# A change to a kernel

A Trainium2 kernel in raw Bass. Each change is traced through the code before it is run; then its result is given, and at the end why.

## The inputs

The reference program's inputs, by name, type and shape:

~~~text
x: float32 [4, 256, 128]
ctx_1024: float32 [4, 1601, 128]
mask_Bx1xSxS2_if1: int32 [4, 1, 256, 1601]
L0_xattn_Wqkv: float32 [384, 128]
L0_xattn_Wout: float32 [128, 128]
L0_xattn_b_out: float32 [128]
L0_xattn_Wgate: float32 [128, 128]
L0_xattn_b_gate: float32 [128]
L0_xattn_gamma: float32 [128]
L0_xattn_beta: float32 [128]
L0_ffn_weight: float32 [128, 128]
L0_ffn_aux_weight1: float32 [128, 128]
L0_ffn_aux_weight2: float32 [128, 128]
L0_ffn_bias: float32 [128]
L1_xattn_wq: float32 [128, 128]
L1_xattn_bq: float32 [128]
L1_xattn_wk: float32 [128, 128]
L1_xattn_bk: float32 [128]
L1_xattn_wv: float32 [128, 128]
L1_xattn_bv: float32 [128]
L1_xattn_wo: float32 [128, 128]
L1_xattn_bo: float32 [128]
L1_ffn_gate_W: float32 [128, 8]
L1_ffn_gate_b: float32 [8]
L1_ffn_expert_W: float32 [8, 128, 128]
L1_ffn_expert_b: float32 [8, 128]
~~~

## The kernel

This version passes the check below. Parts that the changes do not touch are left out, as marked.

~~~python
from contextlib import ExitStack, contextmanager
import concourse.bass as bass
from concourse import mybir
import numpy as np
NB, SQ, SK, D = 4, 256, 1601, 128
H, HD = 16, 8
E = 8
NT = NB * SQ
TS = 124
KT = (SK + TS - 1) // TS
LAST = SK - TS * (KT - 1)
ROWS = SK // KT
# ... lines 13 to 24 left out
VC = HD + 1
# ... lines 26 to 32 left out
AX = mybir.AxisListType
# ... lines 34 to 36 left out
MASK_PIECES = [(c, k, min(k + SK // 2 + 1, SK)) for c in range(2) for k in (0, SK // 2 + 1)]
# ... lines 38 to 40 left out
def stage(nc, G, carried=()):
    used = list(carried)
    def sem(name):
        used.append(nc.alloc_semaphore(name=f"{name}_again"))
        return used[-1]
    G["sem"] = sem
# ... lines 47 to 49 left out
CHUNKS = [(0, 1), (1, 5), (5, 9), (9, KT)]
NC = len(CHUNKS)
CHUNK_KEYS = [(TS * t0, min(TS * t1, SK)) for t0, t1 in CHUNKS]
LOW, HIGH = 6, 7
EPS = 1e-5
KEY_STEPS = [1 + (t1 - t0 + 1) // 2 for t0, t1 in CHUNKS]
COLUMNS = ("b_out", "b_gate", "b_ffn", "bq", "bk", "bv", "bo")
class SideBanks:
# ... lines 58 to 60 left out
    def fill(self, bank, *what):
        self.fillings[bank] += 1
        self.number[(bank, *what)] = self.fillings[bank]
        return self.fillings[bank]
    def of(self, bank, *what):
        return self.number[(bank, *what)]
# ... lines 67 to 73 stand in the diff
        return None
    for at, (b, n) in first.items():
        if slot - at in KEY_OFFSETS[:KEY_STEPS[n]]:
            return b, n, KEY_OFFSETS.index(slot - at)
# ... lines 78 to 87 stand in the diff
def looks_of(j):
    first = sum(sum(LOOKS[i]) for i in LOOKS if i < j)
    ahead, after = LOOKS.get(j, (0, 0))
    return range(first, first + ahead), range(first + ahead, first + ahead + after)
def gate_at(j, slot):
# ... lines 93 to 96 left out
    return steps.index(slot - base) if slot - base in steps else None
CENTRE_EXPERTS_AT = (NB, 24)
def expert_at(j, slot):
    steps = (8, 10, 22, 24, 26, 29)
    return steps.index(slot) if j > NB and slot in steps else None
def main_path(nc, G):
# ... lines 103 to 105 left out
    with ExitStack() as ctx:
        def sb(name, shape, dt=F32):
            return ctx.enter_context(nc.sbuf_tensor(name, shape, dt))
        sems = []
        def sem(name):
            sems.append(nc.alloc_semaphore(name=name))
            return sems[-1]
# ... lines 113 to 124 left out
        x, xn, att = sb("x", [128, NT]), sb("xn", [128, NT]), sb("att", [128, NT])
# ... lines 126 to 148 left out
        tok, ct, cn = sb("ctx_tokens", [128, KT, D]), sb("ctx_turned", [128, SK]), sb("ctx_normed", [128, SK])
        stats, mv = sb("row_stats", [128, KT, 6]), sb("mean_var", [128, KT, 2])
        rs, rs_t, rs_row = sb("rstd", [128, 2, KT]), sb("rstd_turned", [KT, TS]), sb("rstd_rows", [128, KT])
        KW = max(k1 - k0 for k0, k1 in CHUNK_KEYS)
        ka, kb, k1 = sb("k0", [128, 2, KW]), sb("k0_swapped", [128, KW]), sb("k1", [128, 2, KW])
        kp0, kp1 = sb("k0_parts", [128, 2, 3, KW], BF16), sb("k1_parts", [128, 2, 3, KW], BF16)
        v1s = sb("v1", [128, 2, 4, H, VC])
# ... lines 156 to 167 left out
        side = SideBanks()
        made, seen = ({bank: sem(f"side{bank}_{what}") for bank in (LOW, HIGH)} for what in ("filled", "read"))
        (x_in, xrest_in, xtok_in, xtok_rest_in, w0_in, centre_in, beta_in, ident_in, wk1_in, cols_in, q_tab_in, pick_in, gaps_set, zero_rows, late_in, expert_in, r_out, r_in, rt_in, tok_all_in,
         v0_out, q0_out, q_in, k1_in, v1_in, shift_in, mask_in, out_sem) = (sem(n) for n in (
            "x_in", "x_rest_in", "x_tok_in", "x_tok_rest_in", "w0_in", "centre_in", "beta_in", "ident_in", "wk1_in", "cols_in", "q_tab_in", "pick_in", "gaps_set", "zero_rows", "late_in",
            "expert_in", "r_out", "r_in", "rt_in", "tok_all_in", "v0_out", "q0_out", "q_in", "k1_in", "v1_in", "shift_in", "mask_in", "out_sem"))
        tok_in, ct_in = ([sem(f"{a}_in{n}") for n in range(NC)] for a in ("tok", "ct"))
        table_in, bias_in = ([sem(f"{a}_in{n}") for n in range(3)] for a in ("table", "bias"))
        k_in = [sem(f"k_in{n}") for n in range(NC)]
        k0_out, k1_out, v1_out = ([sem(f"{a}_out{s}") for s in range(2)] for a in ("k0", "k1", "v1"))
        (ones_set, power_set, stats_set, values_set, x_stats, x_aggr, x_var, x_pow, spread, qa_ps, qa_scaled, xq_ready, rot_a, rot_b,
         q_full, q_hi, q_rest, q_mid, q_lo, plus, w_scaled) = (sem(n) for n in (
            "ones_set", "power_set", "stats_set", "values_set", "x_stats", "x_aggr", "x_var", "x_pow", "x_spread", "qa_ps", "qa_scaled",
            "xq_ready", "q_cosd", "q_sind", "q_full", "q_hi", "q_rest", "q_mid", "q_lo", "residual_added", "w_scaled"))
        (bn_done, aggr_done, var_done, rs_ready, cn_ready, r_spread, k0_full, hi0, rest0, mid0, lo0, rest1, mid1, lo1) = (sem(n) for n in (
            "bn_done", "aggr_done", "var_done", "rs_ready", "cn_ready", "r_spread", "k0_full", "hi0", "rest0", "mid0", "lo0",
            "rest1", "mid1", "lo1"))
        (scores_ready, probs_ready, probs_used, sums_copied, mask_seen, zeroed, den_ready, den_below, den_inside, batch_done,
         all_inside, checked) = (sem(n) for n in (
            "scores_ready", "probs_ready", "probs_used", "sums_copied", "mask_seen", "zeroed", "den_ready", "den_below", "den_inside",
            "batch_done", "all_inside", "checked"))
        (resid, sq_ready, post_pow, o_diff, gated, q1_hi, q1_rest, q1_mid, q1_lo, bz_summed, folds, gate_exp, gate_step,
# ... lines 190 to 195 stand in the diff
        QL = 16 * len(TERMS)
        N_LATE, N_EXPERT = 8, 5
        GATE_STEPS = 18
        block = ctx.enter_context(nc.Block())
        def chunk_before(b, n, back):
            return divmod(NC * b + n - back, NC)
        def rows_of(t):
            return LAST if t == KT - 1 else TS
        def columns(b):
            return slice(b * SQ, (b + 1) * SQ)
        def last_values(n):
            return (HIGH, LOW)[KEY_STEPS[n] - 2], n
        @block.tensor
        def _(pe):
            def fill(bank, *what):
                n = side.fill(bank, *what)
                if n > 1:
                    pe.wait_ge(seen[bank], n - 1)
# ... lines 214 to 230 left out
            def spread_rstd(bank, n):
                for t in range(*CHUNKS[n]):
                    r = rows_of(t)
                    at = TS * (t - CHUNKS[n][0])
                    last = pe.matmul(ps[:, bank, at:at + r], rs[0:r, 0, t:t + 1].broadcast_to((r, 128)), ident[0:r, 0:r],
                                     start=True, stop=True)
                return last
# ... lines 238 to 264 left out
            def turn_rstd(b):
                pe.wait_ge(rt_in, 16 * b)
                fill(HIGH, "rstd", b)
                pe.transpose(ps[0:TS, HIGH, 0:KT], rs_t[:], ident[0:KT, 0:KT]).then_inc(made[HIGH], 1)
            def keys(b, n, k):
                (t0, t1), (k_0, k_1) = CHUNKS[n], CHUNK_KEYS[n]
                w = k_1 - k_0
                if k == 0:
                    pe.wait_ge(cn_ready, NC * b + n + 1)
                    fill(LOW, "k0", b, n)
                    pe.matmul(ps[:, LOW, 0:w], w0c[:, 2, :], cn[:, k_0:k_1], start=True, stop=True).then_inc(made[LOW], 1)
                    fill(HIGH, "k1", b, n)
                    pe.matmul(ps[:, HIGH, 0:w], wk1[:], ct[:, k_0:k_1], start=True, stop=True).then_inc(made[HIGH], 1)
                else:
                    bank, tiles = (HIGH, LOW)[k - 1], range(t0 + 2 * (k - 1), min(t0 + 2 * k, t1))
                    fill(bank, "v", b, n)
                    for i, t in enumerate(tiles):
                        r = rows_of(t)
                        last = pe.matmul(ps[0:r, bank, 2 * D * i:2 * D * i + 2 * D], ct[:, TS * t:TS * t + r],
                                         wvv.rearrange("p l d -> p (l d)"), start=True, stop=True)
                    last.then_inc(made[bank], 1)
            def sample(j, c):
                if c == 0:
                    pe.wait_ge(q_in, QL * (j + 1))
                    if j < NB:
# ... lines 290 to 307 stand in the diff
                last.then_inc(made[LOW], 1)
            def scores(u):
                j, t, g = u // UB, u % UB // NG, u % NG
                bias, n = j < NB, [t0 for t0, _ in CHUNKS].index(t) if t in [t0 for t0, _ in CHUNKS] else None
                width = rows_of(t)
                at = slice(TS * t, TS * t + width)
# ... lines 314 to 460 left out
            def beside(j, slot):
# ... lines 462 to 485 left out
                if expert_at(j, slot) is not None:
                    experts(j - 5, expert_at(j, slot))
            centre_weights()
            pe.wait_ge(ident_in, 16)
            pe.wait_ge(rs_ready, 1)
            spread_rstd(4, 0).then_inc(r_spread, 1)
# ... lines 492 to 495 left out
            pe.wait_ge(wk1_in, 32)
            for k in range(KEY_STEPS[0]):
# ... lines 498 to 515 stand in the diff
                          start=True, stop=True, skip_group_check=True)
            for u in range(0, NJ * UB, 2):
# ... lines 518 to 533 left out
            fill(HIGH, "least")
            pe.transpose(ps[0:1, HIGH, 0:128], least[:], ident[:]).then_inc(made[HIGH], 1)
        @block.sync
# ... lines 537 to 547 stand in the diff
                sp.dma_start(tok[ROWS:ROWS + 1, 0:SK - KT * ROWS, :], G["ctx"][b:b + 1, KT * ROWS:SK]).then_inc(tok_all_in, 16)
            def load_turned(b):
                bank, n = last_values(NC - 1)
                sp.wait_ge(made[bank], side.of(bank, "v", b - 1, n))
                for n in range(NC):
                    load_turned_chunk(b, n)
            def load_turned_chunk(b, n):
                k_0, k_1 = CHUNK_KEYS[n]
                sp.dma_start(ct[:, k_0:k_1], G["ctx_t"][b, :, k_0:k_1]).then_inc(ct_in[n], 16)
            def store_rstd(b):
                sp.wait_ge(rs_ready, b + 3)
                sp.dma_start(G["r_dram"][b].rearrange("(p t) -> p t", t=KT), rs_row[0:TS, :]).then_inc(r_out, 16)
            def load_rstd(b):
                sp.wait_ge(r_out, 16 * b)
                sp.wait_ge(made[LOW], side.of(LOW, "k0", b - 1, NC - 1))
                sp.dma_start(cn[:], G["r_dram"][b:b + 1, 0:SK].broadcast_to((128, SK))).then_inc(r_in, 16)
            def load_rstd_tiles(b):
                sp.wait_ge(r_out, 16 * b)
# ... lines 566 to 592 stand in the diff
                else:
                    sp.wait_ge(q1_lo, j - NB + 1)
# ... lines 595 to 597 left out
                for r, (part, _) in enumerate(TERMS):
                    sp.dma_start(qst[r::HD, j % 2, :, :], qp[:, part, columns(j % NB)]).then_inc(q_in, 16)
            def load_second(j):
                b = j - NB
                if b == 0:
                    for s in range(2):
                        for out in (k1_out, v1_out):
                            sp.wait_ge(out[s], 16 * NB * NC // 2)
                    sp.wait_ge(v0_out, 16 * NB)
# ... lines 607 to 612 left out
                sp.dma_start(v[:, j % 2], G["v_dram"][1, b]).then_inc(v1_in, 16)
            def load_shift(j):
                sp.wait_ge(seen[LOW], side.of(LOW, "maxima", j))
                for half in range(2):
                    row = HALF * half + SHIFT_ROW
                    sp.dma_start(qst[row:row + 1, j % 2, :, :], shift[H8 * half:H8 * half + H8, :]).then_inc(shift_in, 16)
# ... lines 619 to 628 left out
            def load_tables(n):
                k_0, k_1 = CHUNK_KEYS[n] if n < 2 else (CHUNK_KEYS[2][0], SK)
                for dst, src in ((k_cos, "k_cos"), (k_sin, "k_sin")):
                    sp.dma_start(dst[:, k_0:k_1], G[src][:, k_0:k_1]).then_inc(table_in[n], 16)
            def load_bias(n):
                t0, t1 = ((0, 1), (1, 5), (5, KT))[n]
                sp.dma_start(G["bias_w"][:, TS * t0:TS * t1], G["bias_k"][:, TS * t0:TS * t1]).then_inc(bias_in[n], 16)
                sp.dma_start(G["bias_g"][:, t0:t1, :], G["bias_q"][:, t0:t1, :]).then_inc(bias_in[n], 16)
            load_tokens(0)
            sp.dma_start(xtok[:, 0:2, :], G["x_tok"][:, 0:2, :]).then_inc(xtok_in, 16)
# ... lines 639 to 700 stand in the diff
                    load_shift(j + 1)
                    if j + 2 < NB:
                        load_rstd(j + 2)
                        load_turned(j + 2)
                else:
# ... lines 706 to 712 left out
                    load_shift(j + 1)
# ... lines 714 to 716 left out
            for s in range(2):
                sp.wait_ge(k0_out[s], 16 * NB * NC // 2)
        @block.gpsimd
        def _(pool):
            def look_at_mask(i):
# ... lines 722 to 724 left out
                pool.dma_start(mask_q[:, 0:k_1 - k_0], G["mask"][b, 128 * c:128 * c + 128, k_0:k_1]).then_inc(mask_in, 16)
            def norm_context(b, n):
                k_0, k_1 = CHUNK_KEYS[n]
                pool.wait_ge(ct_in[n], 16 * (b + 1))
                pool.wait_ge(r_in, 16 * b)
                pool.tensor_tensor(cn[:, k_0:k_1], cn[:, k_0:k_1], ct[:, k_0:k_1], ALU.mult).then_inc(cn_ready, 1)
            def power_of(t0, t1):
                pool.wait_ge(var_done, 1 if t0 == 0 else 2 if t1 < KT else 3)
                pool.tensor_tensor(rs[0:TS, 0, t0:t1], rs[0:TS, 0, t0:t1], power[0:TS, t0:t1], ALU.pow).then_inc(rs_ready, 1)
            def power_of_rows(b):
                pool.wait_ge(var_done, b + 3)
                pool.tensor_tensor(rs_row[0:TS, :], rs_row[0:TS, :], power[0:TS, 0:KT], ALU.pow).then_inc(rs_ready, 1)
            def x_power(n, t0, t1):
                pool.wait_ge(x_var, 2 * n + 2)
                pool.tensor_tensor(rab[:, t0:t1, :].rearrange("p t a -> p (t a)"), rab[:, t0:t1, :].rearrange("p t a -> p (t a)"),
                                   power[:, 0:2 * (t1 - t0)], ALU.pow).then_inc(x_pow, 1)
            def parts(b, n):
                c, s = NC * b + n, n % 2
                w = CHUNK_KEYS[n][1] - CHUNK_KEYS[n][0]
                pool.wait_ge(seen[HIGH], side.of(HIGH, "k1", b, n))
                pool.tensor_tensor(k1[:, s, 0:w], k1[:, s, 0:w], kp1[:, s, 0, 0:w], ALU.subtract).then_inc(rest1, 1)
                pool.wait_ge(seen[LOW], side.of(LOW, "k0", b, n))
                pool.tensor_tensor(ka[:, s, 0:w], ka[:, s, 0:w], kb[:, 0:w], ALU.add).then_inc(k0_full, 1)
                pool.wait_ge(hi0, c + 1)
                pool.tensor_tensor(ka[:, s, 0:w], ka[:, s, 0:w], kp0[:, s, 0, 0:w], ALU.subtract).then_inc(rest0, 1)
                pool.wait_ge(mid1, c + 1)
# ... lines 751 to 756 stand in the diff
                else:
                    pool.wait_ge(e_var, k - 2 * NB + 1)
                pool.tensor_tensor(prs[:], prs[:], power[:, 0:TT], ALU.pow).then_inc(post_pow, 1)
            def query_parts(b):
                cols = columns(b)
                pool.wait_ge(q1_hi, b + 1)
                pool.tensor_tensor(ph[:], ph[:], qp[:, 0, cols], ALU.subtract).then_inc(q1_rest, 1)
                pool.wait_ge(q1_mid, b + 1)
# ... lines 765 to 770 stand in the diff
            power_of(*CHUNKS[0])
# ... lines 772 to 806 stand in the diff
                        post_power(2 * (j - 1) + k)
                    query_parts(j - 1)
# ... lines 809 to 817 left out
        def _(act):
# ... lines 819 to 838 left out
            def second_keys(b, n):
                c, s = NC * b + n, n % 2
                w = CHUNK_KEYS[n][1] - CHUNK_KEYS[n][0]
                if c == 0:
                    act.wait_ge(cols_in, 16)
                if c >= 2:
                    act.wait_ge(lo1, c - 1)
                    act.wait_ge(k1_out[s], 16 * (c // 2))
                act.wait_ge(made[HIGH], side.of(HIGH, "k1", b, n))
                act.activation(k1[:, s, 0:w], ps[:, HIGH, 0:w], ACT.Identity, bias=col["bk"])
                act.activation(kp1[:, s, 0, 0:w], ps[:, HIGH, 0:w], ACT.Identity, bias=col["bk"]).then_inc(seen[HIGH], 1)
# ... lines 850 to 854 left out
            def high_of_first(n):
                w = CHUNK_KEYS[n][1] - CHUNK_KEYS[n][0]
                act.wait_ge(k0_full, n + 1)
                act.activation(kp0[:, n, 0, 0:w], ka[:, n, 0:w], ACT.Copy).then_inc(hi0, 1)
            def middle_of_first(n):
                w = CHUNK_KEYS[n][1] - CHUNK_KEYS[n][0]
                act.wait_ge(rest0, n + 1)
                act.activation(kp0[:, n, 1, 0:w], ka[:, n, 0:w], ACT.Copy).then_inc(mid0, 1)
# ... lines 863 to 870 left out
            def place_first_queries(part):
                for r in range(len(TERMS)):
                    if TERMS[r][0] == part:
                        act.dma_start(qst[r::HD, 0, :, :], qp[:, part, columns(0)]).then_inc(q_in, 16)
# ... lines 875 to 884 left out
            act.preload_act_table(ACT.Exp)
            act.wait_ge(made[LOW], side.of(LOW, "weights"))
# ... lines 887 to 906 stand in the diff
                j, i = u // UB, u % UB
                for lag, part in ((2, second_keys), (6, middle_of_second)):
# ... lines 909 to 917 stand in the diff
                if expert_at(j, i - 7) == 1:
                    gate_exps(j - 5)
# ... lines 920 to 926 left out
        def _(dve):
            def half(n):
                return slice(512 * n, 512 * n + 512)
            def x_deviations(t0, t1):
                dve.wait_ge(xtok_in if t0 == 0 else xtok_rest_in, 16)
                for t in range(t0, t1):
                    dve.bn_stats(xst[:, t, :], xtok[:, t, :]).then_inc(x_stats, 1)
                dve.wait_ge(x_stats, t1)
                for t in range(t0, t1):
                    dve.bn_aggr(xmv[:, t, :], xst[:, t, :]).then_inc(x_aggr, 1)
                dve.wait_ge(x_aggr, t1)
                dve.tensor_scalar(rab[:, t0:t1, 0], xmv[:, t0:t1, 1], EPS, None, ALU.add).then_inc(x_var, 1)
                dve.tensor_scalar(rab[:, t0:t1, 1], xmv[:, t0:t1, 1], 1.0 + EPS, EPS * EPS, ALU.mult, ALU.add).then_inc(x_var, 1)
            def turn_first_queries():
# ... lines 941 to 944 left out
                dve.tensor_copy(num[:], ps[:, 3, 0:SQ]).then_inc(qa_scaled, 1)
# ... lines 946 to 988 left out
            def norm_x(k):
                cols = slice(512 * k, 512 * k + 512)
                dve.wait_ge(made[HIGH], side.of(HIGH, "xn", k))
                dve.tensor_copy(xn[:, cols], ps[:, HIGH, :]).then_inc(seen[HIGH], 1)
                dve.wait_ge(seen[HIGH], side.of(HIGH, "xn", k))
                dve.wait_ge(made[LOW], side.of(LOW, "xn", k))
                dve.tensor_tensor(xn[:, cols], xn[:, cols], ps[:, LOW, :], ALU.mult).then_inc(seen[LOW], 1)
            def token_stats(n):
                t0, t1 = CHUNKS[n]
                dve.wait_ge(tok_in[n], 32 if t1 == KT else 16)
                for t in range(t0, t1):
                    r = rows_of(t)
                    dve.bn_stats(stats[0:r, t, :], tok[0:r, t, :]).then_inc(bn_done, 1)
                dve.wait_ge(bn_done, t1)
# ... lines 1003 to 1005 left out
            def deviations(t0, t1):
                dve.wait_ge(aggr_done, t1)
                dve.tensor_scalar(rs[0:TS, 0, t0:t1], mv[0:TS, t0:t1, 1], EPS, None, ALU.add).then_inc(var_done, 1)
            def row_deviations(b):
                dve.wait_ge(tok_all_in, 32 * b)
                for t in range(KT):
                    r = ROWS + (t < SK - KT * ROWS)
                    dve.bn_stats(stats[0:r, t, :], tok[0:r, t, :]).then_inc(bn_done, 1)
                dve.wait_ge(bn_done, KT * (b + 1))
                for t in range(KT):
                    r = ROWS + (t < SK - KT * ROWS)
# ... lines 1017 to 1019 left out
                    dve.wait_ge(r_out, 16 * (b - 1))
                dve.tensor_scalar(rs_row[0:TS, :], mv[0:TS, :, 1], EPS, None, ALU.add).then_inc(var_done, 1)
# ... lines 1022 to 1028 stand in the diff
                dve.wait_ge(made[HIGH], side.of(HIGH, "rstd", b))
                dve.tensor_copy(rs[0:TS, b % 2, :], ps[0:TS, HIGH, 0:KT]).then_inc(seen[HIGH], 1)
                dve.wait_ge(seen[HIGH], side.of(HIGH, "rstd", b))
            def rotate_keys(b, n):
                c, s = NC * b + n, n % 2
                k_0, k_1 = CHUNK_KEYS[n]
                w = k_1 - k_0
                dve.wait_ge(table_in[min(n, 2)], 32)
                if c >= 2:
                    dve.wait_ge(lo0, max(c - 1, 2))
                dve.wait_ge(made[LOW], side.of(LOW, "k0", b, n))
                dve.scalar_tensor_tensor(out=ka[:, s, 0:w], in0=ps[:, LOW, 0:w], scalar=beta_cols[:, 2:3], in1=k_cos[:, k_0:k_1],
                                         op0=ALU.add, op1=ALU.mult)
                if c:
                    dve.wait_ge(k0_full, c)
                for to in range(0, 128, 32):
                    at = to ^ 32
                    last = dve.scalar_tensor_tensor(out=kb[to:to + 32, 0:w], in0=ps[at:at + 32, LOW, 0:w], scalar=beta_cols[at:at + 32, 2:3],
                                                    in1=k_sin[at:at + 32, k_0:k_1], op0=ALU.add, op1=ALU.mult)
                last.then_inc(seen[LOW], 1)
            def high_part(b, n):
# ... lines 1050 to 1053 left out
                dve.wait_ge(k0_out[s], 16 * (c // 2))
                dve.wait_ge(k0_full, c + 1)
# ... lines 1056 to 1061 left out
            def both_values(b, n, k):
                c, s = NC * b + n, n % 2
                t0, t1 = CHUNKS[n]
                if k == 0:
# ... lines 1066 to 1071 left out
                    if n == 0 and b > 1:
                        dve.wait_ge(probs_used, UB * (b - 1))
                        dve.wait_ge(v0_out, 16 * (b - 1))
# ... lines 1075 to 1080 left out
                for p0, p1 in pieces:
# ... lines 1082 to 1086 left out
                    last = dve.tensor_copy(v1s[0:r, s, p0 - t0:p1 - t0, :, 0:HD], both[:, :, 1])
                last.then_inc(seen[bank], 1)
            def keys(b, n):
                rotate_keys(b, n)
                both_values(b, n, 0)
                high_part(b, n)
                if KEY_STEPS[n] > 2:
                    both_values(b, n, 1)
                middle_part(b, n)
            def look_at_mask(i):
                _, k_0, k_1 = MASK_PIECES[i % 4]
                dve.wait_ge(mask_in, 16 * (i + 1))
                at = 2 * NB + i
# ... lines 1100 to 1109 stand in the diff
                    dve.wait_ge(shift_in, 32 * j)
                dve.tensor_scalar(shift[:], ps[0:H, LOW, 0:SQ], -1.0, -MARGIN, ALU.mult, ALU.add).then_inc(seen[LOW], 1)
            def copy_sums(j):
# ... lines 1113 to 1188 left out
            def query_parts(b):
                cols = columns(b)
                dve.wait_ge(seen[HIGH], side.of(HIGH, "q1", b))
                dve.wait_ge(q0_out, 16)
                dve.wait_ge(q_in, QL * (b + 1))
                dve.tensor_copy(qp[:, 0, cols], ph[:]).then_inc(q1_hi, 1)
                dve.wait_ge(q1_rest, b + 1)
                dve.tensor_copy(qp[:, 1, cols], ph[:]).then_inc(q1_mid, 1)
# ... lines 1197 to 1222 left out
            def choose(b):
                def bc(a, shape):
                    return a.broadcast_to(shape)
                first = GATE_STEPS * b
# ... lines 1227 to 1311 left out
            def decide():
                dve.wait_ge(checked, NJ)
                dve.wait_ge(mask_seen, 4 * NB)
                dve.tensor_reduce(least[:], checks[:], AX.X, ALU.min).then_inc(least_ready, 1)
                dve.wait_ge(made[HIGH], side.of(HIGH, "least"))
                dve.tensor_reduce(lowest[:], ps[0:1, HIGH, 0:128], AX.X, ALU.min).then_inc(seen[HIGH], 1)
# ... lines 1318 to 1323 left out
            def scale_weights():
                dve.wait_ge(w0_in, 32)
                dve.tensor_scalar(w0s.rearrange("p i d -> p (i d)"), w0[:].rearrange("p i d -> p (i d)"), gb[:, 0:1], None, ALU.mult)\
                   .then_inc(w_scaled, 1)
            dve.memset(ones_mean[:], 1.0 / D).then_inc(ones_set, 1)
            dve.memset(mv[:].rearrange("p t s -> p (t s)"), 1.0).then_inc(stats_set, 1)
            dve.wait_ge(stats_set, 1)
# ... lines 1331 to 1359 stand in the diff
            keys(0, 3)
            for k in range(2):
# ... lines 1362 to 1373 stand in the diff
            row_deviations(2)
            keys(1, 2)
            keys(1, 3)
            copy_sums(0)
            for j in range(1, NB - 1):
                take_sums(j - 1)
                if j == 1:
                    for k in range(2):
# ... lines 1382 to 1391 stand in the diff
                keys(j + 1, 3)
                for c in range(2):
                    sample_maxima(j + 1, c)
                make_shift(j + 1)
# ... lines 1396 to 1400 left out
            for j in range(NB - 1, NJ):
                take_sums(j - 1)
                if j == NB - 1:
                    query_parts(j - 2)
# ... lines 1405 to 1438 left out
def load_keys(eng, G, layer, b, slot, done, terms=range(len(TERMS))):
# ... lines 1440 to 1448 left out
        sems = [G["sem"](f"{n}_{tag}") for n in
                ("ln_mean", "ln_centred", "ln_squared", "ln_var", "ln_dev", "ln_rstd", "ln_spread", "ln_normed")]
# ... lines 1451 to 1495 left out
        loaded, filled = G["sem"]("reloaded"), G["sem"]("refilled")
# ... lines 1497 to 1523 left out
        q_ready, q_full, hi, rest, mid, lo, stored = (G["sem"](n) for n in (
            "q_ready_redo", "q_full_redo", "q_hi_redo", "q_rest_redo", "q_mid_redo", "q_lo_redo", "q_stored_redo"))
# ... lines 1526 to 1556 left out
def attention_full_maximum(nc, G, layer, att):
    ps = G["ps"]
    bias = layer == 0
    with ExitStack() as ctx:
        def sb(name, shape, dt=F32):
            return ctx.enter_context(nc.sbuf_tensor(f"{name}_redo{layer}", shape, dt))
        def sem(name):
            return G["sem"](f"{name}_redo_{layer}")
# ... lines 1565 to 1849 left out
def gate_output(nc, G, x, xn, att):
    ps = G["ps"]
    with ExitStack() as ctx:
# ... lines 1853 to 1856 left out
        v_full, o_ps, o_ready, z_ps, hb_ready, tanh_ready, diff, gated, plus = (
            G["sem"](n) for n in
# ... lines 1859 to 1903 left out
        prod, hidden0, hidden1, tanh_done = (G["sem"](n) for n in ("prod", "hidden0", "hidden1", "tanh"))
# ... lines 1905 to 1935 left out
        v_full, prod = (G["sem"](n) for n in ("v_full", "o1_ps"))
# ... lines 1937 to 1951 left out
def experts(nc, G, x, xn, ew):
    ps = G["ps"]
    TT = NT // 128
    with ExitStack() as ctx:
        def sb(name, shape, dt=F32):
            return ctx.enter_context(nc.sbuf_tensor(f"{name}_again", shape, dt))
        def sem(name):
            return G["sem"](name)
# ... lines 1960 to 1971 left out
        gs_ps, ct_ps, ct_sb, yp, base_summed, base_ready, weighted, biased, done, out_sem = (sem(n) for n in (
# ... lines 1973 to 2085 left out
def all_again(nc, G):
    with ExitStack() as ctx:
        def sb(name, shape, dt=F32):
            return ctx.enter_context(nc.sbuf_tensor(f"{name}_again", shape, dt))
        x, xn, att = sb("x", [128, NT]), sb("xn", [128, NT]), sb("att", [128, NT])
# ... lines 2091 to 2116 left out
def program(nc, G):
    with ExitStack() as ctx:
        def sb(name, shape, dt=F32):
            return ctx.enter_context(nc.sbuf_tensor(name, shape, dt))
# ... lines 2121 to 2138 left out
def shape_constants():
# ... lines 2140 to 2143 left out
    def parts(a):
        hi, rest = bf16(a.astype(np.float32))
        mid, rest = bf16(rest)
        return hi, mid, bf16(rest)[0]
# ... lines 2148 to 2160 left out
    for t in range(KT):
        k0, k1 = TS * t, min(TS * t + TS, SK)
# ... lines 2163 to 2171 left out
    half = HD // 2
# ... lines 2173 to 2192 left out
    side, group = side_order(), group_order()
# ... lines 2194 to 2213 left out
def kernel(**inputs):
# ... lines 2215 to 2219 left out
    G = {k: nc.dram_tensor(f"in_{k}", a.shape, mybir.dt.from_np(a.dtype), kind="ExternalInput").ap()
         for k, a in arrays.items()}
    for k in ("bias_q", "bias_k"):
        G[k] = G[k].bitcast(BF16)
    G["out"] = nc.dram_tensor("out", (NT, D), F32, kind="ExternalOutput").ap()
    G["k_dram"] = nc.dram_tensor("k_scratch", (2, NB, 128, 3, SK), BF16).ap()
    G["q_dram"] = nc.dram_tensor("q_scratch", (2, 128, 3, NT), BF16).ap()
    G["v_dram"] = nc.dram_tensor("v_scratch", (2, NB, 128, KT, H, VC), F32).ap()
# ... lines 2228 to 2231 left out
~~~

## The check

Each version is built for the chip and then run in the instruction-level simulator with its race detector on. The run must end, and the outputs must be finite and agree with the reference within bounds. A version can fail by a data race, a semaphore race, a deadlock, NaN or inf, wrong values, a read of memory that it has not written, or a refusal by the build. The simulator fills memory that was never written with NaN and refuses most reads of bytes that still belong to an earlier tile.

## Change 1, to the kernel above

~~~diff
--- before.py
+++ after.py
@@ -67,7 +67,7 @@
 KEY_OFFSETS = (0, 3, 5)
 def keys_at(j, slot):
     if j == 0:
-        first = {0: (0, 2), 6: (0, 3), 23: (1, 0), 27: (1, 1), 40: (1, 2), 46: (1, 3)}
+        first = {2: (0, 2), 8: (0, 3), 23: (1, 0), 27: (1, 1), 40: (1, 2), 46: (1, 3)}
     elif j < NB - 1:
         first = {at: (j + 1, n) for n, at in enumerate((7, 11, 18, 25))}
     else:
@@ -78,10 +78,10 @@
     return None
 def sample_at(j):
     return (35, 37, 39) if j == 0 else (33, 35, 37) if j < NB - 1 else (34, 37, 40)
-SPREAD_X_AT = ((0, 11), (0, 14))
-QUERIES_AT = ((0, 13), (0, 16))
+SPREAD_X_AT = ((0, 14), (0, 17))
+QUERIES_AT = ((0, 15), (0, 18))
 TURN_RSTD_AT = {(0, 22): 1, (1, 6): 2, (2, 6): 3}
-CENTRE_X_AT = ((0, 18), (0, 20))
+CENTRE_X_AT = ((0, 20), (0, 33))
 FOLD_AT = ((1, 4), (1, 5))
 PICK_AT = 3
 LOOKS = {1: (0, 1), 2: (0, 1), NB - 1: (1, 3), NB: (1, 3), NB + 1: (1, 2), NB + 2: (1, 2)}
@@ -190,6 +190,7 @@
          expert_sum) = (sem(n) for n in (
             "residual", "post_squared", "post_pow", "o_diff", "gated", "q1_hi", "q1_rest", "q1_mid", "q1_lo", "bz_summed", "folds",
             "gate_exp", "gate_step", "expert_sum"))
+        first_made, first_seen = sem("first_sample"), sem("first_maxima")
         (e_stats, e_aggr, e_var, gw_centred, last_made, last_scaled, last_sum, y_done) = (sem(n) for n in (
             "e_stats", "e_aggr", "e_var", "gate_w_centred", "last_made", "last_scaled", "last_sum", "y_done"))
         least_ready, lowest_ready = sem("least_ready"), sem("lowest_ready")
@@ -290,18 +291,24 @@
                         pe.wait_ge(k_in[0], QL * (j + 1))
                     else:
                         pe.wait_ge(k1_in, QL * (j - NB + 1))
-                for bank in (LOW, HIGH):
-                    fill(bank, "sample", j, c)
+                if j == 0:
+                    pe.wait_ge(qa_scaled, 3)
+                else:
+                    for bank in (LOW, HIGH):
+                        fill(bank, "sample", j, c)
                 for h in range(H8):
-                    for half, bank in enumerate((LOW, HIGH)):
+                    for half, bank in enumerate((2 * c, 2 * c + 1) if j == 0 else (LOW, HIGH)):
                         rows = slice(HALF * half, HALF * half + SAMPLE_ROWS)
                         last = pe.matmul(ps[:, bank, SAMPLE * h:SAMPLE * (h + 1)], qst[rows, j % 2, h, 128 * c:128 * c + 128],
                                          kst[rows, j % 2, h, 0:SAMPLE], start=True, stop=True)
                         if h == H8 - 1:
-                            last.then_inc(made[bank], 1)
+                            last.then_inc(first_made if j == 0 else made[bank], 1)
             def turn_maxima(j):
-                for bank in (LOW, HIGH):
-                    pe.wait_ge(seen[bank], side.of(bank, "sample", j, 1))
+                if j == 0:
+                    pe.wait_ge(first_seen, 4)
+                else:
+                    for bank in (LOW, HIGH):
+                        pe.wait_ge(seen[bank], side.of(bank, "sample", j, 1))
                 fill(LOW, "maxima", j)
                 for c in range(2):
                     last = pe.transpose(ps[0:H, LOW, 128 * c:128 * c + 128], mx[:, c, :], ident[:])
@@ -498,18 +505,19 @@
                 keys(0, 0, k)
             pe.wait_ge(rs_ready, 2)
             spread_rstd(5, 1).then_inc(r_spread, 1)
-            for k in range(KEY_STEPS[1]):
-                keys(0, 1, k)
-            pe.wait_ge(rs_ready, 3)
-            pe.wait_ge(qa_scaled, 3)
-            for n in (2, 3):
-                spread_rstd(n, n).then_inc(r_spread, 1)
+            keys(0, 1, 0)
             for c in range(2):
                 sample(0, c)
             turn_maxima(0)
+            for k in (1, 2):
+                keys(0, 1, k)
             for u in range(2):
-                pe.wait_ge(cn_ready, 3 + u)
                 scores(u)
+            pe.wait_ge(rs_ready, 3)
+            for n in (2, 3):
+                pe.wait_ge(cn_ready, n - 1)
+                spread_rstd(n + 2, n).then_inc(r_spread, 1)
+            pe.wait_ge(cn_ready, 4)
             pe.wait_ge(zeroed, 1)
             for n in range(2):
                 pe.matmul(ps[:, ACC + n, :], zeros[:], zeros[:].unsqueeze(1).broadcast_to((128, 4, 128)),
@@ -537,11 +545,7 @@
         def _(sp):
             def load_tokens(n):
                 t0, t1 = CHUNKS[n]
-                full = min(t1, KT - 1)
-                sp.dma_start(tok[0:TS, t0:full, :], G["ctx"][0, TS * t0:TS * full].rearrange("(t p) d -> p t d", p=TS))\
-                  .then_inc(tok_in[n], 16)
-                if t1 == KT:
-                    sp.dma_start(tok[0:LAST, KT - 1, :], G["ctx"][0, SK - LAST:SK]).then_inc(tok_in[n], 16)
+                sp.dma_start(tok[0:TS, t0:t1, :], G["ctx"][0, TS * t0:TS * t1].rearrange("(t p) d -> p t d", p=TS)).then_inc(tok_in[n], 16)
             def load_token_rows(b):
                 sp.wait_ge(bn_done, KT * b)
                 sp.dma_start(tok[0:ROWS, :, :], G["ctx"][b, 0:KT * ROWS].rearrange("(p t) d -> p t d", t=KT)).then_inc(tok_all_in, 16)
@@ -566,27 +570,16 @@
                 if b > 1:
                     sp.wait_ge(made[HIGH], side.of(HIGH, "rstd", b - 1))
                 sp.dma_start(rs_t[:], G["r_dram"][b].rearrange("(t p) -> t p", p=TS)).then_inc(rt_in, 16)
-            def place_keys(b, n):
+            def place_keys(b, n, which=(0, 1, 2)):
                 c, s = NC * b + n, n % 2
                 k_0, k_1 = CHUNK_KEYS[n]
                 if n == 0 and b > 1:
                     sp.wait_ge(scores_ready, UB * (b - 1))
-                for part, done in enumerate((hi0, mid0, lo0)):
-                    sp.wait_ge(done, c + 1)
+                for part in which:
+                    sp.wait_ge((hi0, mid0, lo0)[part], c + 1)
                     for r in range(len(TERMS)):
                         if TERMS[r][1] == part:
                             sp.dma_start(kst[r::HD, b % 2, :, k_0:k_1], kp0[:, s, part, 0:k_1 - k_0]).then_inc(k_in[n], 16)
-            def store_keys(b, n):
-                c, s = NC * b + n, n % 2
-                (t0, t1), (k_0, k_1) = CHUNKS[n], CHUNK_KEYS[n]
-                sp.dma_start(G["k_dram"][0, b, :, :, k_0:k_1], kp0[:, s, :, 0:k_1 - k_0]).then_inc(k0_out[s], 16)
-                bank, _ = last_values(n)
-                sp.wait_ge(seen[bank], side.of(bank, "v", b, n))
-                sp.dma_start(G["v_dram"][1, b, :, t0:t1], v1s[:, s, 0:t1 - t0]).then_inc(v1_out[s], 16)
-                sp.wait_ge(lo1, c + 1)
-                sp.dma_start(G["k_dram"][1, b, :, :, k_0:k_1], kp1[:, s, :, 0:k_1 - k_0]).then_inc(k1_out[s], 16)
-                if n == NC - 1:
-                    sp.dma_start(G["v_dram"][0, b], v[:, b % 2]).then_inc(v0_out, 16)
             def load_queries_of(j):
                 if j < NB:
                     sp.wait_ge(q_lo, 2)
@@ -639,62 +632,51 @@
             load_turned_chunk(0, 0)
             sp.dma_start(x[:, 0:SQ], G["x_t"][:, 0:SQ]).then_inc(x_in, 16)
             load_tables(0)
-            load_tokens(1)
             load_turned_chunk(0, 1)
             load_tables(1)
             load_bias(0)
-            load_tokens(2)
-            load_tokens(3)
-            load_turned_chunk(0, 2)
-            load_turned_chunk(0, 3)
+            for n in (2, 3):
+                load_turned_chunk(0, n)
             sp.wait_ge(gaps_set, 2)
             place_keys(0, 0)
-            place_keys(0, 1)
-            load_shift(0)
             load_bias(1)
             load_tables(2)
+            place_keys(0, 1, (0, 1))
+            load_shift(0)
+            place_keys(0, 1, (2,))
             sp.dma_start(xtok[:, 2:XT, :], G["x_tok"][:, 2:XT, :]).then_inc(xtok_rest_in, 16)
             sp.dma_start(x[:, SQ:NT], G["x_t"][:, SQ:NT]).then_inc(xrest_in, 16)
             load_bias(2)
-            store_keys(0, 0)
-            store_keys(0, 1)
             load_token_rows(1)
             sp.dma_start(G["pick"][:], G["pick_in"]).then_inc(pick_in, 16)
             place_keys(0, 2)
             store_rstd(1)
+            load_rstd_tiles(1)
             place_keys(0, 3)
-            load_rstd_tiles(1)
+            load_rstd(1)
             load_turned(1)
-            load_rstd(1)
             load_token_rows(2)
-            store_keys(0, 2)
-            store_keys(0, 3)
             load_queries_of(1)
             sp.wait_ge(gaps_set, 3)
             place_keys(1, 0)
             for n in late:
                 if n != "columns":
                     sp.dma_start(late[n][:], G[n]).then_inc(late_in, 16)
-            store_keys(1, 0)
             place_keys(1, 1)
             load_shift(1)
-            store_keys(1, 1)
             sp.dma_start(G["q_dram"][0], qp[:]).then_inc(q0_out, 16)
             store_rstd(2)
+            load_rstd_tiles(2)
             place_keys(1, 2)
-            load_rstd_tiles(2)
-            store_keys(1, 2)
             load_rstd(2)
             load_turned(2)
             place_keys(1, 3)
-            store_keys(1, 3)
             load_token_rows(3)
             for j in range(1, NJ - 1):
                 load_queries_of(j + 1)
                 if j + 1 < NB:
                     for n in range(NC):
                         place_keys(j + 1, n)
-                        store_keys(j + 1, n)
                         if j + 2 < NB and n == 2:
                             store_rstd(j + 2)
                             load_rstd_tiles(j + 2)
@@ -751,6 +733,18 @@
                 pool.tensor_tensor(kp1[:, s, 2, 0:w], k1[:, s, 0:w], kp1[:, s, 1, 0:w], ALU.subtract).then_inc(lo1, 1)
                 pool.wait_ge(mid0, c + 1)
                 pool.tensor_tensor(kp0[:, s, 2, 0:w], ka[:, s, 0:w], kp0[:, s, 1, 0:w], ALU.subtract).then_inc(lo0, 1)
+            def store_keys(b, n):
+                c, s = NC * b + n, n % 2
+                (t0, t1), (k_0, k_1) = CHUNKS[n], CHUNK_KEYS[n]
+                pool.wait_ge(lo0, c + 1)
+                pool.dma_start(G["k_dram"][0, b, :, :, k_0:k_1], kp0[:, s, :, 0:k_1 - k_0]).then_inc(k0_out[s], 16)
+                bank, _ = last_values(n)
+                pool.wait_ge(seen[bank], side.of(bank, "v", b, n))
+                pool.dma_start(G["v_dram"][1, b, :, t0:t1], v1s[:, s, 0:t1 - t0]).then_inc(v1_out[s], 16)
+                pool.wait_ge(lo1, c + 1)
+                pool.dma_start(G["k_dram"][1, b, :, :, k_0:k_1], kp1[:, s, :, 0:k_1 - k_0]).then_inc(k1_out[s], 16)
+                if n == NC - 1:
+                    pool.dma_start(G["v_dram"][0, b], v[:, b % 2]).then_inc(v0_out, 16)
             def post_power(k):
                 if k < 2 * NB:
                     pool.wait_ge(seen[HIGH], side.of(HIGH, "var", k))
@@ -765,6 +759,36 @@
                 pool.tensor_tensor(qp[:, 2, cols], ph[:], qp[:, 1, cols], ALU.subtract).then_inc(q1_lo, 1)
             def ones_of_keys(slot, h0, h1):
                 pool.memset(kst[:, slot, h0:h1].rearrange("p h k -> p (h k)").bitcast(F32), BF16_ONES).then_inc(gaps_set, 1)
+            def load_tokens(n):
+                t0, t1 = CHUNKS[n]
+                full = min(t1, KT - 1)
+                pool.dma_start(tok[0:TS, t0:full, :], G["ctx"][0, TS * t0:TS * full].rearrange("(t p) d -> p t d", p=TS))\
+                    .then_inc(tok_in[n], 16)
+                if t1 == KT:
+                    pool.dma_start(tok[0:LAST, KT - 1, :], G["ctx"][0, SK - LAST:SK]).then_inc(tok_in[n], 16)
+            def ones_of_values(slot):
+                pool.memset(v[:, slot, :, :, HD:VC].rearrange("p t h c -> p (t h c)"), 1.0).then_inc(values_set, 1)
+            def all_parts(n):
+                w = CHUNK_KEYS[n][1] - CHUNK_KEYS[n][0]
+                pool.wait_ge(seen[LOW], side.of(LOW, "k0", 0, n))
+                pool.tensor_tensor(ka[:, n, 0:w], ka[:, n, 0:w], kb[:, 0:w], ALU.add).then_inc(k0_full, 1)
+                pool.wait_ge(k0_full, n + 1)
+                if n == 0:
+                    pool.tensor_copy(kp0[:, n, 0, 0:w], ka[:, n, 0:w]).then_inc(hi0, 1)
+                pool.wait_ge(hi0, n + 1)
+                pool.tensor_tensor(ka[:, n, 0:w], ka[:, n, 0:w], kp0[:, n, 0, 0:w], ALU.subtract).then_inc(rest0, 1)
+                pool.wait_ge(rest0, n + 1)
+                if n == 0:
+                    pool.tensor_copy(kp0[:, n, 1, 0:w], ka[:, n, 0:w]).then_inc(mid0, 1)
+                pool.wait_ge(mid0, n + 1)
+                pool.tensor_tensor(kp0[:, n, 2, 0:w], ka[:, n, 0:w], kp0[:, n, 1, 0:w], ALU.subtract).then_inc(lo0, 1)
+            def second_parts(n):
+                w = CHUNK_KEYS[n][1] - CHUNK_KEYS[n][0]
+                pool.wait_ge(seen[HIGH], side.of(HIGH, "k1", 0, n))
+                pool.tensor_tensor(k1[:, n, 0:w], k1[:, n, 0:w], kp1[:, n, 0, 0:w], ALU.subtract).then_inc(rest1, 1)
+                pool.wait_ge(mid1, n + 1)
+                pool.tensor_tensor(kp1[:, n, 2, 0:w], k1[:, n, 0:w], kp1[:, n, 1, 0:w], ALU.subtract).then_inc(lo1, 1)
+            load_tokens(1)
             pool.memset(power[:], -0.5).then_inc(power_set, 1)
             pool.memset(qst[:].rearrange("p s h n -> p (s h n)").bitcast(F32), 0.0).then_inc(zero_rows, 1)
             pool.wait_ge(power_set, 1)
@@ -772,35 +796,46 @@
             x_power(0, 0, 2)
             ones_of_keys(0, 0, H8 // 2)
             power_of(*CHUNKS[1])
-            pool.memset(v[:, 0].rearrange("p t h c -> p (t h c)"), 1.0).then_inc(values_set, 1)
-            pool.memset(v1s[:].rearrange("p s t h c -> p (s t h c)"), 1.0).then_inc(values_set, 1)
-            parts(0, 0)
+            ones_of_values(0)
+            pool.memset(v1s[:, :, :, :, HD:VC].rearrange("p s t h c -> p (s t) h c"), 1.0).then_inc(values_set, 1)
+            for n in (2, 3):
+                load_tokens(n)
+            all_parts(0)
             pool.memset(zeros[:], 0.0).then_inc(zeroed, 1)
+            second_parts(0)
+            all_parts(1)
+            second_parts(1)
+            for n in range(2):
+                store_keys(0, n)
             power_of(CHUNKS[2][0], KT)
-            parts(0, 1)
             ones_of_keys(1, 0, H8)
-            pool.memset(v[:, 1].rearrange("p t h c -> p (t h c)"), 1.0).then_inc(values_set, 1)
+            ones_of_values(1)
             parts(0, 2)
+            store_keys(0, 2)
             x_power(1, 2, XT)
             power_of_rows(1)
             parts(0, 3)
+            store_keys(0, 3)
             for b in range(1, NB):
                 for n in range(NC):
                     norm_context(b, n)
-                if b == 1:
-                    pool.wait_ge(seen[LOW], side.of(LOW, "xn", 1))
-                    pool.tensor_tensor(x[:], x[:], xn[:], ALU.add).then_inc(plus, 1)
                 if b == 2:
                     look_at_mask(0)
                 for n in range(NC):
                     parts(b, n)
+                    store_keys(b, n)
+                    if b == 1 and n == 1:
+                        pool.wait_ge(seen[LOW], side.of(LOW, "xn", 1))
+                        pool.tensor_tensor(x[:], x[:], xn[:], ALU.add).then_inc(plus, 1)
+                    if b == NB - 1 and n == 1:
+                        query_parts(0)
                     if b + 1 < NB and n == 2:
                         power_of_rows(b + 1)
                 if b > 1:
                     look_at_mask(b - 1)
                     for k in range(2):
                         post_power(2 * (b - 2) + k)
-                    query_parts(b - 2)
+            query_parts(1)
             for j in range(NB - 1, NJ - 1):
                 if j <= NB:
                     for k in range(2):
@@ -887,20 +922,18 @@
             act.activation(w0c[:, 0:4, :].rearrange("p i d -> p (i d)"), ps[:, LOW, :], ACT.Copy).then_inc(seen[LOW], 1)
             second_keys(0, 0)
             high_queries(0)
-            high_of_first(0)
             act.wait_ge(zero_rows, 1)
             act.wait_ge(q_hi, 1)
             place_first_queries(0)
-            middle_of_first(0)
             middle_queries(0)
             act.wait_ge(q_mid, 1)
             place_first_queries(1)
             middle_of_second(0, 0)
             act.wait_ge(q_lo, 1)
             place_first_queries(2)
-            second_keys(0, 1)
             high_of_first(1)
             middle_of_first(1)
+            second_keys(0, 1)
             middle_of_second(0, 1)
             for u in range(NJ * UB):
                 exp(u)
@@ -909,9 +942,9 @@
                     key = keys_at(*divmod(u - lag, UB))
                     if key is not None and key[2] == 0:
                         part(*key[:2])
-                if (j, i - 5) == QUERIES_AT[1]:
+                if (j, i - 4) == QUERIES_AT[1]:
                     high_queries(1)
-                if (j, i - 8) == QUERIES_AT[1]:
+                if (j, i - 6) == QUERIES_AT[1]:
                     middle_queries(1)
                 if gate_at(j, i - 3) in (0, 4):
                     gate(j - 1, gate_at(j, i - 3))
@@ -1022,7 +1055,7 @@
             def norm_context(n):
                 k_0, k_1 = CHUNK_KEYS[n]
                 dve.wait_ge(ct_in[n], 16)
-                bank = (4, 5, 2, 3)[n]
+                bank = 4 + n % 2
                 dve.wait_ge(r_spread, n + 1)
                 dve.tensor_tensor(cn[:, k_0:k_1], ct[:, k_0:k_1], ps[:, bank, 0:k_1 - k_0], ALU.mult).then_inc(cn_ready, 1)
             def copy_turned_rstd(b):
@@ -1100,10 +1133,13 @@
                 dve.tensor_reduce(checks[:, at:at + 1], mask_q[:, 0:k_1 - k_0], AX.X, ALU.min, apply_absolute_value=True)\
                    .then_inc(mask_seen, 1)
             def sample_maxima(j, c):
-                for half_, bank in enumerate((LOW, HIGH)):
-                    dve.wait_ge(made[bank], side.of(bank, "sample", j, c))
+                for half_, bank in enumerate((2 * c, 2 * c + 1) if j == 0 else (LOW, HIGH)):
+                    if j == 0:
+                        dve.wait_ge(first_made, 2 * c + half_ + 1)
+                    else:
+                        dve.wait_ge(made[bank], side.of(bank, "sample", j, c))
                     dve.tensor_reduce(mx[:, c, H8 * half_:H8 * half_ + H8], ps[:, bank, :].rearrange("p (h k) -> p h k", k=SAMPLE),
-                                      AX.X, ALU.max).then_inc(seen[bank], 1)
+                                      AX.X, ALU.max).then_inc(first_seen if j == 0 else seen[bank], 1)
             def make_shift(j):
                 dve.wait_ge(made[LOW], side.of(LOW, "maxima", j))
                 if j:
@@ -1331,29 +1367,29 @@
             dve.memset(kst[:, 0, H8 // 2:H8].rearrange("p h k -> p (h k)").bitcast(F32), BF16_ONES).then_inc(gaps_set, 1)
             token_stats(0)
             deviations(*CHUNKS[0])
+            scale_weights()
             x_deviations(0, 2)
-            scale_weights()
+            norm_context(0)
             token_stats(1)
             deviations(*CHUNKS[1])
-            norm_context(0)
             copy_betas()
             turn_first_queries()
             rotate_keys(0, 0)
             rest_of_queries(0)
+            norm_context(1)
             both_values(0, 0, 0)
-            norm_context(1)
             low_queries(0)
+            rotate_keys(0, 1)
+            for c in range(2):
+                sample_maxima(0, c)
+            make_shift(0)
             token_stats(2)
             token_stats(3)
             deviations(CHUNKS[2][0], KT)
-            rotate_keys(0, 1)
             for k in range(2):
                 both_values(0, 1, k)
             for n in (2, 3):
                 norm_context(n)
-            for c in range(2):
-                sample_maxima(0, c)
-            make_shift(0)
             keys(0, 2)
             x_deviations(2, XT)
             row_deviations(1)
@@ -1362,12 +1398,12 @@
                 norm_queries(k)
                 turn_queries(k)
             rest_of_queries(1)
-            for k in range(2):
-                norm_x(k)
+            norm_x(0)
             copy_turned_rstd(1)
             low_queries(1)
             keys(1, 0)
             keys(1, 1)
+            norm_x(1)
             for c in range(2):
                 sample_maxima(1, c)
             make_shift(1)
@@ -1382,10 +1418,10 @@
                         fold_weights(k)
                 copy_turned_rstd(j + 1)
                 check_sums(j - 1)
+                keys(j + 1, 0)
+                keys(j + 1, 1)
                 if j > 1:
                     query_parts(j - 2)
-                keys(j + 1, 0)
-                keys(j + 1, 1)
                 if j + 2 < NB:
                     row_deviations(j + 2)
                 keys(j + 1, 2)
~~~

### Trace

1. The diff, hunk by hunk.
 - Slot tables: `keys_at` for j=0 moves (0,2) from 6 to 2 and (0,3) from 6-based to 8; SPREAD_X, QUERIES and CENTRE_X slots move.
 - New semaphores `first_made`, `first_seen`.
 - PE `sample(0,c)` writes banks 2c and 2c+1; `turn_maxima(0)` waits `first_seen` 4.
 - PE prologue: sample before values of chunk 1; scores before the spreads; spreads of chunks 2, 3 go to banks 4, 5.
 - SP: `load_tokens` shortened; `place_keys` gets `which`; `store_keys` leaves SP; loads reordered.
 - Pool: `store_keys`, `load_tokens`, `all_parts`, `second_parts`, `ones_of_values`; memsets of `v`, `v1s` narrowed to column HD; residual add and `query_parts` moved.
 - ACT: `high_of_first(0)`, `middle_of_first(0)` removed, chunk 1 ones moved before `second_keys(0,1)`.
 - DVE: prologue reordered, `norm_context` bank 4+n%2, `sample_maxima(0)` on banks 0..3, `norm_x(1)` and `query_parts` moved.

2. Key steps. KT = (1601+123)//124 = 13, LAST = 1601-1488 = 113. CHUNKS are (0,1),(1,5),(5,9),(9,13); KEY_STEPS = 2,3,3,3. Slots for j=0: (0,2) at 2,5,7; (0,3) at 8,11,13. SPREAD_X at 14,17, QUERIES 15,18, CENTRE 20,33; (1,0) at 23,26; (1,1) 27,30,32; (1,2) 40. TURN_RSTD 22; sample 35,37,39. No slot repeats; step 33 is free. The side order is key(0,2), key(0,3), spread 0, queries 0, spread 1, queries 1, centre 0, rstd, keys(1,0), keys(1,1), centre 1, sample(1).

3. Does DVE follow that side order? DVE: keys(0,2), x_deviations, row_deviations(1), keys(0,3), then loop spread/turn queries, rest_of_queries(1), norm_x(0), copy_turned_rstd(1), low_queries(1), keys(1,0), keys(1,1), norm_x(1), sample_maxima(1). It matches: xn 0 before rstd, xn 1 after keys(1,1). The `keys` bank fills wait for seen counts in order, and these agree.

4. The seen counters: are increments in fill order? LOW, chunk 1: k0(0,1) by rotate_keys, then maxima(0) fill, then v(0,1,k=2) uses LOW ((HIGH,LOW)[1]). PE order: keys(0,1,0) fills LOW k0, HIGH k1; turn_maxima fills LOW; keys k=1 fills HIGH, k=2 fills LOW. DVE: rotate_keys(0,1), sample_maxima, make_shift (LOW), both_values k 0 and 1. Order agrees. HIGH k1(0,1) is read by ACT in `second_keys(0,1)`.

5. Deadlock in the prologue? PE sample(0,0) waits `q_in` QL and `k_in[0]` QL. k_in[0] comes from SP `place_keys(0,0)`, after hi0, mid0, lo0 ≥ 1, from Pool `all_parts(0)`. That waits seen[LOW] k0(0,0), from DVE rotate_keys(0,0). Before this Pool runs `power_of(*CHUNKS[1])`, waiting var_done 2. DVE reaches deviations(CHUNKS[1]) after norm_context(0), which needs r_spread 1 from PE, which needs rs_ready 1 (Pool power_of chunk 0, earlier). Closed. q_in needs ACT place_first_queries 0,1,2: q_lo comes from DVE low_queries(0), before rotate_keys(0,1).

6. Does DVE reach low_queries(0)? norm_context(1) needs r_spread 2, from PE spread_rstd(5,1), after keys(0,0,*) . both_values(0,0,0) follows. PE keys(0,0,1) fills HIGH after k1(0,0) seen, by ACT second_keys(0,0). Does any ACT operation before wait on something late? high_queries(0) needs DVE's query work, which precedes. ACT `middle_of_second(0,0)` waits rest1 ≥ 1 from Pool `second_parts(0)`, after all_parts(0). Pool all_parts(0) now makes hi0 itself, so no ACT dependence. Closed; no cycle.

7. ACT then runs high_of_first(1): waits k0_full 2, from Pool all_parts(1), after second_parts(0): this waits mid1 ≥ 1 from ACT middle_of_second(0,0), before. Then all_parts(1) waits seen LOW k0(0,1), DVE rotate_keys(0,1), which waits `k0_full` 1. It then waits hi0 ≥ 2 from ACT, rest0 2, mid0 2: ACT order high, middle. Good. second_parts(1) waits seen[HIGH] k1(0,1): ACT second_keys(0,1) next. mid1 2 from middle_of_second(0,1). Good.

8. Banks 0 to 3 in sample(0): the earlier occupant is queries' psum, `qa_scaled` 3, bank 3 read by DVE with `qa_scaled`. The kept wait covers the three reads; the old spread into banks 2,3 used the same wait. Do other prologue readers use banks 0..3 after? rest_of_queries is hidden, but q_in needs q_lo, hence all query parts done. Scores(0), scores(1) then write some score banks, and turn_maxima waits first_seen 4 first. Closed: the sample reads are done before scores start.

9. scores(u) before spreads: u=0,1 need q, k and shift rows, `shift_in`; SP place_keys(0,1,(0,1)) then load_shift(0) then part 2. load_shift waits seen[LOW] maxima(0). DVE make_shift(0) depends on PE sample(0), which of the key loads needs only k_in[0]. SP's place_keys(0,1,(0,1)) waits hi0 2, mid0 2, served by step 7. gaps_set: `sp.wait_ge(gaps_set, 2)` unchanged. The kst chunk-0 keys for sample: SAMPLE = 512/8 = 64 columns, within chunk 0. Closed.

10. Spreads to banks 4, 5: PE writes bank 4 for n=2 after cn_ready ≥ 1, bank 5 after cn_ready ≥ 2; DVE reads bank 4+n%2 = 4, 5. cn_ready 1 means norm_context(0) read bank 4. Then zero matmuls on ACC wait cn_ready 4. Do scores(0), scores(1) touch banks 4, 5? ACC+n with two banks is 4,5 and scores occupy 0..3. Consistent. DVE norm_context(2) needs r_spread 3, needing rs_ready 3 from Pool `power_of(CHUNKS[2][0], KT)`. x_power uses x_pow, so rs_ready is not miscounted.

11. Pool before that: store_keys(0,0) waits seen[v(0,0)], store_keys(0,1) waits `seen[bank]` for last_values(1) = (HIGH,LOW)[1] = LOW, v(0,1). That increment is DVE both_values(0,1,1). DVE's order ahead of it: token_stats(2), token_stats(3), deviations, both_values. None wait for Pool's rs_ready 3. token_stats(2) needs tok_in[2], Pool's load_tokens(2), issued before all_parts(0). both_values(0,1,·) may wait for values_set and v1_out; c<2 leaves the first round free. Closed.

12. values_set: before, three memsets: v[:,0] 1, v1s 2, v[:,1] 3. Now ones_of_values(0), v1s, ones_of_values(1): the same counts. Narrowed memset leaves columns 0..HD-1 unwritten. v1s is stored as `v1s[:, s, 0:t1-t0]`, all 128 partitions, all columns. For t=KT-1, r = 113, so partitions 113..127 of tile 12 and 124..127 of every tile would never be written by `tensor_copy(v1s[0:r, ...])`. `pool.dma_start(G["v_dram"][1, b, :, t0:t1], v1s[:, s, 0:t1 - t0])` with v1s `[128, 2, 4, H, VC]` reads partitions 124..127, columns 0:8.

13. Is that a failing read? Formerly the memset of 1.0 covered all partitions and columns of v1s. Now those bytes are NaN filler unless written in hidden lines. The hidden `both_values` lines 1066 to 1086 include `pieces` and copies over `0:r`; the printed copy covers only `0:r`. Rows 124..127 hold filler; `pool.dma_start(G["v_dram"][0, b], v[:, b % 2])` reads the same kind of bytes of `v`. The simulator has NaN fill; the check names a read of memory never written. The consuming matmul presumably takes rows `0:rows_of(t)`, so compute would not meet the filler, but a DMA copy of it carries NaN.

14. Does the reader of a DMA with NaN filler stop the run? For comparison, the passing code's `kp0[:, s, :, 0:w]` is fully written, and `q_dram` from qp also. `rs_t`, `r_dram` reads take only bytes written before them. So no printed passing DMA copies filler. Chunk 0 in slot 0 has only tile 0 and stores 0:1, within limits. Whether `pieces` writes up to 128 rows is not printed. r in the shown line is a per-piece row count; with ct columns ending at TS*t+r, the PSUM rows written are `0:r`, so a copy of 128 rows would itself read PSUM rows not written. The filler rows therefore stand on any schedule.

15. Remaining: operand legality. The v1s memset uses `rearrange("p s t h c -> p (s t) h c")`, a [128,8,16,1] pattern: s stride equals 4·H·VC, so (s t) merges. ones_of_values merges t,h,c with c of size 1: t stride H·VC = 144, h stride 9, so (t h c) merges at stride 9. Legal. Pool DMA is SWDGE, and no cast is involved. `all_parts` tensor_copy fp32 to BF16 on Pool is SBUF only.

16. Pool store_keys in the b loop: after parts(b,n), waits seen v(b,n) by DVE. DVE `keys` for (b,n) runs both_values before middle_part; DVE keys(b,n+1) waits k0_full c, served. For b=1: after parts(1,1) and store, Pool waits seen xn 1, DVE norm_x(1) right after keys(1,1). PE centre 1 at slot 33 after v(1,1) at 32. For b=3: query_parts(0) on Pool after n=1; DVE query_parts(0) at j=2 after keys(3,1). Matched.

17. Weighing. Order and counts close throughout. The riskiest point is the stores of partitions 124..127 in `v` and `v1s`, whose only printed writer of all columns there ahead of the stores was the removed full memset. It would occur on every schedule at store_keys(0,0), provided the simulator objects to a DMA read of unwritten bytes. The forecast is a failure at that read.

Verdict before the run: it reads memory that it has not written, or goes out of bounds (chance of passing: 35 in 100).

### Result

The version read memory that it had not written, or went out of bounds.

~~~text
RuntimeError: Attempt to read data for sbuf tensor v1 (id: 74) accessed memory that's partially uninitialized
~~~

## Trying a fix

Steps 12 and 13 found it: the message's `v1` is `v1s`, whose rows below the copies lost their only printed writer. The slot stores of `v` have the same slip. Both memsets must again cover every column; trimming the stores would leave `load_second` reading unwritten `v_scratch` rows.

~~~diff
--- before.py
+++ after.py
@@ -768,5 +768,5 @@
                     pool.dma_start(tok[0:LAST, KT - 1, :], G["ctx"][0, SK - LAST:SK]).then_inc(tok_in[n], 16)
             def ones_of_values(slot):
-                pool.memset(v[:, slot, :, :, HD:VC].rearrange("p t h c -> p (t h c)"), 1.0).then_inc(values_set, 1)
+                pool.memset(v[:, slot].rearrange("p t h c -> p (t h c)"), 1.0).then_inc(values_set, 1)
             def all_parts(n):
                 w = CHUNK_KEYS[n][1] - CHUNK_KEYS[n][0]
@@ -798,5 +798,5 @@
             power_of(*CHUNKS[1])
             ones_of_values(0)
-            pool.memset(v1s[:, :, :, :, HD:VC].rearrange("p s t h c -> p (s t) h c"), 1.0).then_inc(values_set, 1)
+            pool.memset(v1s[:].rearrange("p s t h c -> p (s t h c)"), 1.0).then_inc(values_set, 1)
             for n in (2, 3):
                 load_tokens(n)
~~~

Every byte of `v` and `v1s` is written before a store reads it, and `values_set` still counts to 3 in the same order. The wider memsets now overlap the columns that `both_values` writes, so its left-out waits on `values_set` must order them, as they likely did before the change. The larger risk is a second fault in the moved stores or the reordered prologue, which the early stop hid; the counts recounted so far close, so a pass is likelier. Chance of passing: 76 in 100.

The patched version passed the check.

The pass confirms that the two full memsets cure the fault and that the moved stores and reordered prologue hold in the simulator; the version was not run on a chip. The narrower memsets are given up. "Both memsets must again cover every column" is too strong: `HD:VC` plus all columns of partitions 96 to 127 would fill the rows too. No run tests `v` alone. The `values_set` waits rest on left-out lines.

## Why change 1 failed

The check refuses most reads of memory that the version has not written, and a DMA store counts as such a read. Before the change, the full memsets gave every row a value ahead of the whole-partition stores.

On a chip the DMA would copy old bytes to scratch. Whether any matmul uses those rows stands in left-out lines, so harm is unclear (not run).

The trace in hindsight. The forecast was right. Step 12 decided it by setting the narrowed memset against the 128-partition store, and step 13 placed the filler there. Step 1 is false in "moves (0,2) from 6 to 2": the printed table has (0,2) going from 0 to 2, and (0,3) from 6 to 8. The slip does not touch the finding. Step 12 also overstates the last tile for `v1s`: chunks 1 and 3 share slot 1, so tile 12 reuses the place of tile 4, whose 124 rows cover partitions 113 to 123. Only 124 to 127 stay unwritten there.

Steps 8 and 10 rest on left-out lines for the users of banks 0 to 3 and for ACC = 4. Step 9 assumes H8 = 8. Step 13's "presumably" about `rows_of(t)` stays open. Step 14 is too strong in "would itself read PSUM rows not written": before the values of chunk 1, for example, the matmul into `ps[:, HIGH, 0:w]` had written all 128 partitions of the first 496 columns of that bank, so such a copy would take old values there. The `0:r` of the printed copy carries the finding without that argument.

The first run settles step 17's proviso: the simulator does object. It stopped before most of the orderings traced. The patched version ran to the end without a race or a deadlock, which agrees with the steps that found those orderings closed. The same narrowing in `v` never showed in a message of its own, and the patched version no longer has it.

To carry over. When a memset is narrowed to fewer columns, list every later read that takes in the dropped columns, whole-partition DMA stores included, and check that the remaining writers have written, before each read, every partition of those columns that the read takes.
